# A change to a kernel

A Trainium2 kernel in Tile for eight cores. Each change is traced through the code before it is run; then its result is given, and at the end why.

## The inputs

From the reference program:

~~~python
kernel_name = 'mk_conv_seq_d1_conv_nchw512_d5b107'
_drawn_inputs = setup_float32
def setup_float32(seed: int = 0):
    np.random.seed(seed)
    _w = jnp.asarray
    def _rec_inputs():
        import jax
        import jax.numpy as jnp
        _gk = jax.random.key(0)
        x = 7.22e-05 + 1 * jax.random.normal(jax.random.fold_in(_gk, 1), (16, 512, 32, 32), jnp.float32)
        return x
    x = _rec_inputs()
    def _L0_conv_setup():
        import jax, jax.numpy as jnp
        import numpy as np
        NUM_HEADS = 8
        NUM_GROUPS = 32
        EPS = 1e-05
        def group_norm(x, scale, bias):
            b, c, t = x.shape
            xg = x.reshape(b, NUM_GROUPS, c // NUM_GROUPS, t)
            mean = xg.mean(axis=(2, 3), keepdims=True)
            var = xg.var(axis=(2, 3), keepdims=True)
            xn = ((xg - mean) * jax.lax.rsqrt(var + EPS)).reshape(b, c, t)
            return xn * scale[None, :, None] + bias[None, :, None]
        key = jax.random.key(0)
        ks = jax.random.split(key, 3)
        b, c, h, w = (16, 512, 32, 32)
        x = jax.random.normal(ks[0], (b, c, h, w), dtype=jnp.float32)
        gn_scale = jnp.ones((c,), jnp.float32)
        gn_bias = jnp.zeros((c,), jnp.float32)
        w_qkv = jax.random.normal(ks[1], (3 * c, c), jnp.float32) * c ** (-0.5)
        b_qkv = jnp.zeros((3 * c,), jnp.float32)
        w_proj = jax.random.normal(ks[2], (c, c), jnp.float32) * c ** (-0.5)
        b_proj = jnp.zeros((c,), jnp.float32)
        return {'x': x, 'gn_scale': gn_scale, 'gn_bias': gn_bias, 'w_qkv': w_qkv, 'b_qkv': b_qkv, 'w_proj': w_proj, 'b_proj': b_proj}
    _L0_conv_all = _L0_conv_setup()
    _L0_conv_in = {k: v for k, v in _L0_conv_all.items() if k in ('gn_scale', 'gn_bias', 'w_qkv', 'b_qkv', 'w_proj', 'b_proj', )}
    del _L0_conv_all
    return {
        "x": x,
        "L0_conv_gn_scale": _L0_conv_in["gn_scale"],
        "L0_conv_gn_bias": _L0_conv_in["gn_bias"],
        "L0_conv_w_qkv": _L0_conv_in["w_qkv"],
        "L0_conv_b_qkv": _L0_conv_in["b_qkv"],
        "L0_conv_w_proj": _L0_conv_in["w_proj"],
        "L0_conv_b_proj": _L0_conv_in["b_proj"],
    }
def setup_float32(seed=0):
    import zlib
    import numpy as np
    out = dict(_drawn_inputs(seed))
    spreads = {'L0_conv_gn_scale': (1.0, 0.545),
     'L0_conv_gn_bias': (0.0, 0.1),
     'L0_conv_b_qkv': (0.0, 0.1),
     'L0_conv_b_proj': (0.0, 0.1)}
    factors = {}
    for name, (base, spread) in spreads.items():
        noise = np.random.default_rng([zlib.crc32(name.encode()), seed]).standard_normal(out[name].shape)
        drawn = base * np.exp(spread * noise) if base else spread * noise
        out[name] = jnp.asarray(drawn.astype(out[name].dtype))
    for name, factor in factors.items():
        out[name] = (out[name] * factor).astype(out[name].dtype)
    return out
def setup_inputs():
    return {k: jnp.asarray(v).astype(jnp.bfloat16) for k, v in setup_float32(0).items()}
~~~

## The kernel

This version passes the check below.

~~~python
import numpy as np
import concourse.bass as bass
from concourse import mybir
from concourse.replica_groups import get_cc_xor_peer_info
BF = mybir.dt.bfloat16
F32 = mybir.dt.float32
ALU = mybir.AluOpType
ACT = mybir.ActivationFunctionType
ENG = mybir.EngineType
PSUM = bass.MemoryType.PSUM
NCORE = 8
IMG = 2
C = 512
T = 1024
CT = 4
NT = 8
NP = 4
EPS = 1e-5
ARMS = 512
ROUNDS = [(0, 0, 512), (0, 512, 512), (1, 0, 512), (1, 512, 256), (1, 768, 128), (1, 896, 128)]
def input_shard_spec():
    return {"x": (("core_a", "core_b", "hbm"), None, None, None)}
def kernel(tc, ins, outs):
    nc = tc.nc
    x = ins["x"].rearrange("b c h w -> b c (h w)")
    wqkv, wproj = ins["L0_conv_w_qkv"], ins["L0_conv_w_proj"]
    out = outs[0].rearrange("b c h w -> b c (h w)")
    ident_d = nc.inline_tensor(np.eye(128, dtype=np.float32), name="ident_c")
    grp = np.kron(np.eye(8, dtype=np.float32), np.full((16, 16), 1.0 / 16, np.float32))
    grp_d = nc.inline_tensor(grp, name="grp_c")
    recv = nc.dram_tensor("recv_buf", [NCORE, IMG, C, T], BF)
    import contextlib
    st = contextlib.ExitStack()
    with st:
        const = st.enter_context(tc.tile_pool(name="const", bufs=1))
        raw = st.enter_context(tc.tile_pool(name="raw", bufs=1))
        big = st.enter_context(tc.tile_pool(name="big", bufs=1))
        work = st.enter_context(tc.tile_pool(name="work", bufs=2))
        ppool = st.enter_context(tc.tile_pool(name="pp", bufs=4))
        opool = st.enter_context(tc.tile_pool(name="op", bufs=1))
        ps_s = st.enter_context(tc.tile_pool(name="ps_s", bufs=3, space=PSUM))
        ps_a = st.enter_context(tc.tile_pool(name="ps_a", bufs=1, space=PSUM))
        ps_m = st.enter_context(tc.tile_pool(name="ps_m", bufs=1, space=PSUM))
        cc = st.enter_context(tc.collective(
            replica_groups=[list(range(NCORE))], shared_outs=[recv[:, :, :, :]], sems=len(ROUNDS)))
        st.enter_context(tc.manual_schedule(engines={ENG.PE, ENG.Activation, ENG.DVE}))
        x_sb = [big.tile([128, CT, T], BF, name=f"x{i}") for i in range(IMG)]
        xn = [big.tile([128, CT, T], BF, name=f"xn{i}") for i in range(IMG)]
        wq_raw = raw.tile([128, 12, C], BF, name="wq_raw")
        wp_raw = raw.tile([128, CT, C], BF, name="wp_raw")
        ident_f = raw.tile([128, 128], F32, name="ident_f")
        grp_sb = const.tile([128, 128], F32, name="grp")
        xv = [x[i].rearrange("(ct p) t -> p ct t", p=128) for i in range(IMG)]
        for ct in range(CT):
            nc.sync.dma_start(out=x_sb[0][:, ct, :], in_=xv[0][:, ct, :])
        nc.gpsimd.dma_start(out=ident_f[:], in_=ident_d[:, :])
        wv = wqkv.rearrange("(j two t d) c -> two d t j c", j=NP, two=2, t=3)
        wq_r4 = wq_raw[:].rearrange("p (t j) c -> p t j c", t=3)
        for t in (1, 0, 2):
            for two in range(2):
                nc.gpsimd.dma_start(out=wq_r4[64 * two:64 * two + 64, t], in_=wv[two, :, t])
        nc.sync.dma_start(out=grp_sb[:], in_=grp_d[:, :])
        gam = const.tile([128, CT], BF, name="gam")
        bet = const.tile([128, CT], BF, name="bet")
        nc.sync.dma_start(out=gam[:], in_=ins["L0_conv_gn_scale"].rearrange("(ct p) -> p ct", p=128))
        nc.sync.dma_start(out=bet[:], in_=ins["L0_conv_gn_bias"].rearrange("(ct p) -> p ct", p=128))
        bqk = const.tile([128, 2, NP], BF, name="bqk")
        bq_v = ins["L0_conv_b_qkv"].rearrange("(j two t d) -> two d t j", j=NP, two=2, t=3)
        for two in range(2):
            for t in range(2):
                nc.sync.dma_start(out=bqk[64 * two:64 * two + 64, t, :], in_=bq_v[two, :, t])
        bv_row = const.tile([1, C], BF, name="bv_row")
        nc.sync.dma_start(out=bv_row[:].rearrange("o (h d) -> o h d", d=64),
                          in_=ins["L0_conv_b_qkv"].rearrange("(o h t d) -> t o h d", o=1, t=3, d=64)[2])
        bp = const.tile([128, CT], BF, name="bp")
        nc.sync.dma_start(out=bp[:], in_=ins["L0_conv_b_proj"].rearrange("(ct p) -> p ct", p=128))
        nc.sync.dma_start(out=x_sb[1][:], in_=xv[1])
        nc.sync.dma_start(out=wp_raw[:], in_=wproj.rearrange("(ot p) c -> p ot c", p=128))
        ident = const.tile([128, 128], BF, name="ident")
        nc.vector.tensor_copy(ident[:], ident_f[:])
        ones1 = const.tile([1, 128], BF, name="ones1")
        nc.vector.memset(ones1[:], 1.0)
        mhalf = const.tile([128, CT], F32, name="mhalf")
        nc.gpsimd.memset(mhalf[:], -0.5)
        wT = big.tile([128, CT, 12 * 128], BF, name="wT")
        wpT = big.tile([128, CT, C], BF, name="wpT")
        def w_transposes(src, tile_i, dst, col, evac):
            ps = ps_s.tile([128, CT, 128], BF, tag="s")
            for ct in range(CT):
                nc.tensor.transpose(ps[:, ct, :], src[:, tile_i, ct * 128:ct * 128 + 128], ident[:])
            evac(dst[:, :, col * 128:col * 128 + 128], ps[:])
        def act_copy(o, i):
            nc.scalar.copy(o, i)
        def stats(i, ct, st_t):
            for hf in range(2):
                nc.vector.bn_stats(st_t[:, ct, hf, :], x_sb[i][:, ct, hf * 512:hf * 512 + 512])
        def norm(i, st_t, psum_tile):
            mv = work.tile([128, CT, 2], F32, tag="mv")
            for ct in range(CT):
                nc.vector.bn_aggr(mv[:, ct, :], st_t[:, ct])
            sq = work.tile([128, CT], F32, tag="sq")
            nc.vector.tensor_tensor(sq[:], mv[:, :, 0], mv[:, :, 0], ALU.mult)
            nc.vector.tensor_tensor(mv[:, :, 1], mv[:, :, 1], sq[:], ALU.add)
            nc.tensor.matmul(psum_tile, lhsT=grp_sb[:], rhs=mv[:].rearrange("p a b -> p (a b)"), start=True, stop=True)
            g = work.tile([128, CT, 2], F32, tag="g")
            nc.vector.tensor_copy(g[:].rearrange("p a b -> p (a b)"), psum_tile)
            var = work.tile([128, CT], F32, tag="var")
            nc.vector.tensor_tensor(var[:], g[:, :, 0], g[:, :, 0], ALU.mult)
            nc.vector.tensor_tensor(var[:], g[:, :, 1], var[:], ALU.subtract)
            nc.vector.tensor_scalar(var[:], var[:], EPS, None, ALU.add)
            rstd = work.tile([128, CT], F32, tag="rstd")
            nc.gpsimd.tensor_tensor(rstd[:], var[:], mhalf[:], ALU.pow)
            a = work.tile([128, CT], F32, tag="ga")
            nc.vector.tensor_tensor(a[:], rstd[:], gam[:], ALU.mult)
            b = work.tile([128, CT], F32, tag="gb")
            nc.vector.tensor_tensor(b[:], g[:, :, 0], a[:], ALU.mult)
            nc.vector.tensor_tensor(b[:], bet[:], b[:], ALU.subtract)
            for ct in range(CT):
                nc.vector.tensor_scalar(xn[i][:, ct, :], x_sb[i][:, ct, :], a[:, ct:ct + 1], b[:, ct:ct + 1], ALU.mult, ALU.add)
        st0 = work.tile([128, CT, 2, 6], F32, tag="st")
        for ct in range(CT):
            stats(0, ct, st0)
        for col in (4, 5, 6, 7, 0, 1, 2, 3, 8, 9, 10, 11):
            w_transposes(wq_raw, col, wT, col, act_copy)
        bv_ps = ps_m.tile([128, C], F32, tag="m")
        nc.tensor.matmul(bv_ps[:], lhsT=ones1[:], rhs=bv_row[:], start=True, stop=True)
        bv = const.tile([128, 8, 64], BF, name="bv")
        nc.scalar.copy(bv[:].rearrange("p h d -> p (h d)"), bv_ps[:])
        gps = ps_m.tile([128, C], F32, tag="m")
        norm(0, st0, gps[:, 0:2 * CT])
        q = [big.tile([128, NP, T], BF, name=f"q{i}") for i in range(IMG)]
        k = [big.tile([128, NP, T], BF, name=f"k{i}") for i in range(IMG)]
        vT = [big.tile([128, NT, 8, 66], BF, name=f"v{i}") for i in range(IMG)]
        for i in range(IMG):
            nc.gpsimd.memset(vT[i][:, :, :, 64:65], 1.0)
        def qk_group(i, typ, j, hf, ps, on_act=False):
            col = typ * 4 + j
            for ct in range(CT):
                nc.tensor.matmul(ps, lhsT=wT[:, ct, col * 128:col * 128 + 128],
                                 rhs=xn[i][:, ct, hf * 512:hf * 512 + 512], start=ct == 0, stop=ct == CT - 1)
            dst = (q if typ == 0 else k)[i][:, j, hf * 512:hf * 512 + 512]
            if on_act:
                nc.scalar.activation(dst, ps, ACT.Identity, bias=bqk[:, typ, j:j + 1])
            else:
                nc.vector.tensor_scalar(dst, ps, bqk[:, typ, j:j + 1], None, ALU.add)
        def v_group(i, s, ps):
            for ct in range(CT):
                nc.tensor.matmul(ps, lhsT=xn[i][:, ct, s * 128:s * 128 + 128],
                                 rhs=wT[:, ct, 1024:1536], start=ct == 0, stop=ct == CT - 1)
            nc.vector.tensor_tensor(vT[i][:, s, :, 0:64], ps.rearrange("p (h d) -> p h d", d=64), bv[:], ALU.add)
        rden = const.tile([128, IMG, NT, 8], F32, name="rden")
        order = [(i, tt, j) for i in range(IMG) for tt in range(NT) for j in range(NP)]
        P = {}
        AV = {}
        attn = {}
        stage = {}
        def s_pair(n):
            i, tt, j = order[n]
            tiles = [ps_s.tile([128, NT, 128], F32, tag="s", name="pss") for _ in range(2)]
            for s in range(NT):
                for two in range(2):
                    nc.tensor.matmul(tiles[two][:, s, :],
                                     lhsT=k[i][64 * two:64 * two + 64, j, s * 128:s * 128 + 128],
                                     rhs=q[i][64 * two:64 * two + 64, j, tt * 128:tt * 128 + 128],
                                     start=s % 4 == 0, stop=s % 4 == 3, skip_group_check=True)
            P[n] = []
            for two in range(2):
                p = ppool.tile([128, NT, 128], BF, tag="p")
                nc.scalar.activation(p[:], tiles[two][:], ACT.Exp, scale=0.125)
                P[n].append(p)
        def av_unit(n, two):
            i, tt, j = order[n]
            if j % 2 == 0 and two == 0:
                AV[0] = ps_a.tile([128, 4, 65], F32, tag="av", name="av")
            av = AV[0]
            slot = 2 * (j % 2) + two
            for s in range(NT):
                nc.tensor.matmul(av[:, slot, :], lhsT=P[n][two][:, s, :], rhs=vT[i][:, s, 2 * j + two, 0:65],
                                 start=(slot == 0 and s == 0), stop=(slot == 3 and s == NT - 1), skip_group_check=True)
            if slot == 3:
                if j == 1:
                    attn[(i, tt)] = work.tile([128, 8, 64], BF, tag="attn", name="attn")
                rd = rden[:, i, tt, 2 * j - 2:2 * j + 2]
                nc.vector.reciprocal(rd, av[:, :, 64])
                nc.vector.tensor_tensor(attn[(i, tt)][:, 2 * j - 2:2 * j + 2, :], av[:, :, 0:64],
                                        rd.unsqueeze(2).to_broadcast([128, 4, 64]), ALU.mult)
        attnT = {}
        def tr_task(i, tt):
            ps = ps_m.tile([128, CT, 128], BF, tag="m")
            a = attn.pop((i, tt))[:].rearrange("p h d -> p (h d)")
            for ct in range(CT):
                nc.tensor.transpose(ps[:, ct, :], a[:, ct * 128:ct * 128 + 128], ident[:])
            t = work.tile([128, CT, 128], BF, tag="attnT")
            nc.vector.tensor_copy(t[:], ps[:])
            attnT[(i, tt)] = t
        def proj_task(i, tt):
            t = attnT.pop((i, tt))
            ps = ps_m.tile([128, CT, 128], F32, tag="m")
            for ot in range(CT):
                for ct in range(CT):
                    nc.tensor.matmul(ps[:, ot, :], lhsT=wpT[:, ct, ot * 128:ot * 128 + 128], rhs=t[:, ct, :],
                                     start=(ot == 0 and ct == 0), stop=(ot == CT - 1 and ct == CT - 1), skip_group_check=True)
            r = next(r for r, (ri, c0, n) in enumerate(ROUNDS) if ri == i and c0 <= tt * 128 < c0 + n)
            _, c0, n = ROUNDS[r]
            if tt * 128 == c0:
                stage[r] = opool.tile([128, CT, n], BF, name=f"stage{r}")
            o = stage[r]
            for ot in range(CT):
                nc.vector.scalar_tensor_tensor(o[:, ot, tt * 128 - c0:tt * 128 - c0 + 128], ps[:, ot, :], bp[:, ot:ot + 1],
                                               x_sb[i][:, ot, tt * 128:tt * 128 + 128], ALU.add, ALU.add)
            if tt * 128 + 128 == c0 + n:
                send(r)
        def send(r):
            i, c0, n = ROUNDS[r]
            nc.sync.dma_start(out=out[i].rearrange("(ot p) t -> p ot t", p=128)[:, :, c0:c0 + n], in_=stage[r][:])
            for arm in tc.SwitchCoreId([ENG.Pool, ENG.SP], n=ARMS):
                me = arm.logical % NCORE
                if me:
                    peer = get_cc_xor_peer_info(arm.logical, me, node_id_4=arm.node_id_4)
                    cc.remote_dma(recv[me, i].rearrange("(ot p) t -> p ot t", p=128)[:, :, c0:c0 + n], stage[r][:],
                                  remote_sem=cc.sems[r], pid=peer.peer_pid, routing_id=peer.peer_routing_id,
                                  dma_engine_mask=peer.peer_dma_mask)
                else:
                    inc = sum(bin(get_cc_xor_peer_info(arm.logical + s, s, node_id_4=arm.node_id_4).peer_dma_mask).count("1")
                              for s in range(1, NCORE))
                    src = recv[1:NCORE, i, :, c0:c0 + n]
                    if r == 0:
                        cc.wait_entry_barrier(synchronizes=[recv[:, :, :, :]])
                    cc.wait_inc(cc.sems[r], inc, acquire=[src])
                    dst = out.rearrange("(r i) c t -> r i c t", i=IMG)[1:NCORE, i, :, c0:c0 + n]
                    nc.sync.dma_start(out=dst, in_=src)
        def big_ps():
            return ps_s.tile([128, 512], F32, tag="s", name="pss")[:]
        for j in range(NP):
            for hf in range(2):
                qk_group(0, 1, j, hf, big_ps(), on_act=True)
            qk_group(0, 0, j, 0, big_ps(), on_act=True)
        for s in range(NT):
            v_group(0, s, big_ps())
        def m_ps():
            return ps_m.tile([128, 512], F32, tag="m", name="psm")[:]
        tasks = []
        for col in range(CT):
            tasks.append((2, lambda col=col: w_transposes_m(col)))
        def w_transposes_m(col):
            ps = ps_m.tile([128, CT, 128], BF, tag="m")
            for ct in range(CT):
                nc.tensor.transpose(ps[:, ct, :], wp_raw[:, col, ct * 128:ct * 128 + 128], ident[:])
            nc.vector.tensor_copy(wpT[:, :, col * 128:col * 128 + 128], ps[:])
        st1 = work.tile([128, CT, 2, 6], F32, tag="st")
        def gn1():
            for ct in range(CT):
                stats(1, ct, st1)
            norm(1, st1, m_ps()[:, 0:2 * CT])
        for j in range(NP):
            tasks.append((12, lambda j=j: qk_group(0, 0, j, 1, m_ps())))
        tasks.append((6, gn1))
        for j in range(NP):
            for hf in range(2):
                tasks.append((30, lambda j=j, hf=hf: qk_group(1, 1, j, hf, m_ps())))
            tasks.append((30, lambda j=j: qk_group(1, 0, j, 0, m_ps())))
        for s in range(NT):
            tasks.append((31, lambda s=s: v_group(1, s, m_ps())))
        for j in range(NP):
            tasks.append((46, lambda j=j: qk_group(1, 0, j, 1, m_ps())))
        N = len(order)
        s_pair(0)
        pending = []
        ntask = len(tasks)
        done = 0
        for n in range(N):
            if n + 1 < N:
                s_pair(n + 1)
            av_unit(n, 0)
            i, tt, j = order[n]
            if j == 1 and pending:
                proj_task(*pending.pop(0))
            target = {True: min(ntask - 4, int((n + 1) * (ntask - 4) / 30 + 0.999)),
                      False: min(ntask, ntask - 4 + max(0, (n - 31) // 3))}[n < 31]
            while done < target:
                tasks[done][1]()
                done += 1
            av_unit(n, 1)
            if j == NP - 1:
                tr_task(i, tt)
                pending.append((i, tt))
        while pending:
            proj_task(*pending.pop(0))
~~~

## The check

Each version is built for the chip and then run in the instruction-level simulator with its race detector on. The run must end, and the outputs must be finite and agree with the reference within bounds. A version can fail by a data race, a semaphore race, a deadlock, NaN or inf, wrong values, a read of memory that it has not written, or a refusal by the build. The simulator fills memory that was never written with NaN and refuses most reads of bytes that still belong to an earlier tile. Tile gives a tile its slot at its first write; tiles of one tag take their slots in the order in which the code first writes them, while other ready work may be reordered; a deadlock over slots is found when the kernel is built. The race detector takes semaphore waits and drains, with what follows from them, as order. Queue order serves between TensorE's matmuls and transposes, except in the row-tile case below; on another engine it does not order a compute instruction's write after an earlier compute instruction's read, whatever the distance. It also counts as data races, when nothing orders them, two engines on one PSUM bank and 32-partition quadrant, reads included; two matmuls from different row tiles of one tiling mode into one bank and quadrant; and two Pool instructions in which different Q7 cores both read or both write the same 16 partitions, the cores being counted from each operand's start partition. A wait on an engine's compute instruction covers its earlier compute instructions. Most reads of SBUF or PSUM bytes last written under another tensor's name are refused, padding included.

## Change 1, to the kernel above

~~~diff
--- before.py
+++ after.py
@@ -1,6 +1,8 @@
+import contextlib
 import numpy as np
 import concourse.bass as bass
 from concourse import mybir
+from concourse.masks import make_identity
 from concourse.replica_groups import get_cc_xor_peer_info
 BF = mybir.dt.bfloat16
 F32 = mybir.dt.float32
@@ -17,64 +19,76 @@
 NP = 4
 EPS = 1e-5
 ARMS = 512
-ROUNDS = [(0, 0, 512), (0, 512, 512), (1, 0, 512), (1, 512, 256), (1, 768, 128), (1, 896, 128)]
+ROUNDS = [(0, 0, 512, False), (0, 512, 512, False), (1, 0, 512, False),
+          (1, 512, 256, True), (1, 768, 128, True), (1, 896, 128, True)]
+LO, HI = slice(0, 64), slice(64, 128)
+HALF = (LO, HI)
 def input_shard_spec():
     return {"x": (("core_a", "core_b", "hbm"), None, None, None)}
+def sync_dep():
+    return mybir.DependencyInfo(mybir.DependencyClass.Sync, mybir.DependencyReason.DATA)
 def kernel(tc, ins, outs):
     nc = tc.nc
     x = ins["x"].rearrange("b c h w -> b c (h w)")
     wqkv, wproj = ins["L0_conv_w_qkv"], ins["L0_conv_w_proj"]
     out = outs[0].rearrange("b c h w -> b c (h w)")
-    ident_d = nc.inline_tensor(np.eye(128, dtype=np.float32), name="ident_c")
     grp = np.kron(np.eye(8, dtype=np.float32), np.full((16, 16), 1.0 / 16, np.float32))
     grp_d = nc.inline_tensor(grp, name="grp_c")
     recv = nc.dram_tensor("recv_buf", [NCORE, IMG, C, T], BF)
-    import contextlib
-    st = contextlib.ExitStack()
-    with st:
-        const = st.enter_context(tc.tile_pool(name="const", bufs=1))
-        raw = st.enter_context(tc.tile_pool(name="raw", bufs=1))
-        big = st.enter_context(tc.tile_pool(name="big", bufs=1))
-        work = st.enter_context(tc.tile_pool(name="work", bufs=2))
-        ppool = st.enter_context(tc.tile_pool(name="pp", bufs=4))
-        opool = st.enter_context(tc.tile_pool(name="op", bufs=1))
-        ps_s = st.enter_context(tc.tile_pool(name="ps_s", bufs=3, space=PSUM))
-        ps_a = st.enter_context(tc.tile_pool(name="ps_a", bufs=1, space=PSUM))
-        ps_m = st.enter_context(tc.tile_pool(name="ps_m", bufs=1, space=PSUM))
+    with contextlib.ExitStack() as st:
+        pool = lambda *a, **k: st.enter_context(tc.tile_pool(*a, **k))
+        const = pool(name="const", bufs=1)
+        raw = pool(name="raw", bufs=1)
+        big = pool(name="big", bufs=1)
+        work = pool(name="work", bufs=2)
+        ppool = pool(name="pp", bufs=8)
+        opool = pool(name="op", bufs=1)
+        ps_s = pool(name="ps_s", bufs=2, space=PSUM)
+        ps_1 = pool(name="ps_1", bufs=1, space=PSUM)
+        recv_sb = {r: opool.tile([128, NCORE - 1, CT, n], BF, name=f"recv_sb{r}")
+                   for r, (_, _, n, sb) in enumerate(ROUNDS) if sb}
         cc = st.enter_context(tc.collective(
-            replica_groups=[list(range(NCORE))], shared_outs=[recv[:, :, :, :]], sems=len(ROUNDS)))
+            replica_groups=[list(range(NCORE))],
+            shared_outs=[recv[:, :, :, :]] + [t[:] for t in recv_sb.values()], sems=len(ROUNDS)))
         st.enter_context(tc.manual_schedule(engines={ENG.PE, ENG.Activation, ENG.DVE}))
+        def relay(before, after):
+            nop = nc.gpsimd.nop()
+            tc.add_manual_dep(nop.ins, before.ins.name, sync_dep(), reason="row tiles share a bank")
+            tc.add_manual_dep(after.ins, nop.ins.name, sync_dep(), reason="row tiles share a bank")
         x_sb = [big.tile([128, CT, T], BF, name=f"x{i}") for i in range(IMG)]
         xn = [big.tile([128, CT, T], BF, name=f"xn{i}") for i in range(IMG)]
-        wq_raw = raw.tile([128, 12, C], BF, name="wq_raw")
+        wq_raw = raw.tile([128, NP, 3, C], BF, name="wq_raw")
         wp_raw = raw.tile([128, CT, C], BF, name="wp_raw")
         ident_f = raw.tile([128, 128], F32, name="ident_f")
         grp_sb = const.tile([128, 128], F32, name="grp")
+        gam = const.tile([128, CT], BF, name="gam")
+        bet = const.tile([128, CT], BF, name="bet")
+        bqk = const.tile([128, 2, NP], BF, name="bqk")
+        bv_row = const.tile([1, C], BF, name="bv_row")
+        bp = const.tile([128, CT], BF, name="bp")
         xv = [x[i].rearrange("(ct p) t -> p ct t", p=128) for i in range(IMG)]
+        wv = wqkv.rearrange("(j two t d) c -> j two d t c", j=NP, two=2, t=3)
+        bq_v = ins["L0_conv_b_qkv"].rearrange("(j two t d) -> two d t j", j=NP, two=2, t=3)
+        def load_w(j, eng):
+            for two in range(2):
+                eng.dma_start(out=wq_raw[HALF[two], j], in_=wv[j, two])
+        make_identity(nc, ident_f[:])
         for ct in range(CT):
             nc.sync.dma_start(out=x_sb[0][:, ct, :], in_=xv[0][:, ct, :])
-        nc.gpsimd.dma_start(out=ident_f[:], in_=ident_d[:, :])
-        wv = wqkv.rearrange("(j two t d) c -> two d t j c", j=NP, two=2, t=3)
-        wq_r4 = wq_raw[:].rearrange("p (t j) c -> p t j c", t=3)
-        for t in (1, 0, 2):
-            for two in range(2):
-                nc.gpsimd.dma_start(out=wq_r4[64 * two:64 * two + 64, t], in_=wv[two, :, t])
+        load_w(0, nc.scalar)
+        load_w(1, nc.scalar)
         nc.sync.dma_start(out=grp_sb[:], in_=grp_d[:, :])
-        gam = const.tile([128, CT], BF, name="gam")
-        bet = const.tile([128, CT], BF, name="bet")
         nc.sync.dma_start(out=gam[:], in_=ins["L0_conv_gn_scale"].rearrange("(ct p) -> p ct", p=128))
         nc.sync.dma_start(out=bet[:], in_=ins["L0_conv_gn_bias"].rearrange("(ct p) -> p ct", p=128))
-        bqk = const.tile([128, 2, NP], BF, name="bqk")
-        bq_v = ins["L0_conv_b_qkv"].rearrange("(j two t d) -> two d t j", j=NP, two=2, t=3)
         for two in range(2):
             for t in range(2):
-                nc.sync.dma_start(out=bqk[64 * two:64 * two + 64, t, :], in_=bq_v[two, :, t])
-        bv_row = const.tile([1, C], BF, name="bv_row")
+                nc.sync.dma_start(out=bqk[HALF[two], t, :], in_=bq_v[two, :, t])
         nc.sync.dma_start(out=bv_row[:].rearrange("o (h d) -> o h d", d=64),
                           in_=ins["L0_conv_b_qkv"].rearrange("(o h t d) -> t o h d", o=1, t=3, d=64)[2])
-        bp = const.tile([128, CT], BF, name="bp")
+        load_w(2, nc.sync)
+        load_w(3, nc.sync)
+        nc.sync.dma_start(out=x_sb[1][:], in_=xv[1])
         nc.sync.dma_start(out=bp[:], in_=ins["L0_conv_b_proj"].rearrange("(ct p) -> p ct", p=128))
-        nc.sync.dma_start(out=x_sb[1][:], in_=xv[1])
         nc.sync.dma_start(out=wp_raw[:], in_=wproj.rearrange("(ot p) c -> p ot c", p=128))
         ident = const.tile([128, 128], BF, name="ident")
         nc.vector.tensor_copy(ident[:], ident_f[:])
@@ -82,207 +96,301 @@
         nc.vector.memset(ones1[:], 1.0)
         mhalf = const.tile([128, CT], F32, name="mhalf")
         nc.gpsimd.memset(mhalf[:], -0.5)
-        wT = big.tile([128, CT, 12 * 128], BF, name="wT")
+        wT = big.tile([128, CT, NP, 3, 128], BF, name="wT")
         wpT = big.tile([128, CT, C], BF, name="wpT")
-        def w_transposes(src, tile_i, dst, col, evac):
-            ps = ps_s.tile([128, CT, 128], BF, tag="s")
-            for ct in range(CT):
-                nc.tensor.transpose(ps[:, ct, :], src[:, tile_i, ct * 128:ct * 128 + 128], ident[:])
-            evac(dst[:, :, col * 128:col * 128 + 128], ps[:])
-        def act_copy(o, i):
-            nc.scalar.copy(o, i)
-        def stats(i, ct, st_t):
-            for hf in range(2):
-                nc.vector.bn_stats(st_t[:, ct, hf, :], x_sb[i][:, ct, hf * 512:hf * 512 + 512])
-        def norm(i, st_t, psum_tile):
-            mv = work.tile([128, CT, 2], F32, tag="mv")
-            for ct in range(CT):
-                nc.vector.bn_aggr(mv[:, ct, :], st_t[:, ct])
-            sq = work.tile([128, CT], F32, tag="sq")
-            nc.vector.tensor_tensor(sq[:], mv[:, :, 0], mv[:, :, 0], ALU.mult)
-            nc.vector.tensor_tensor(mv[:, :, 1], mv[:, :, 1], sq[:], ALU.add)
+        def norm(i, mv, psum_tile):
+            sq = work.tile([128, CT], F32, tag="sq", name="sq")
             nc.tensor.matmul(psum_tile, lhsT=grp_sb[:], rhs=mv[:].rearrange("p a b -> p (a b)"), start=True, stop=True)
-            g = work.tile([128, CT, 2], F32, tag="g")
+            g = work.tile([128, CT, 2], F32, tag="g", name="g")
             nc.vector.tensor_copy(g[:].rearrange("p a b -> p (a b)"), psum_tile)
-            var = work.tile([128, CT], F32, tag="var")
-            nc.vector.tensor_tensor(var[:], g[:, :, 0], g[:, :, 0], ALU.mult)
-            nc.vector.tensor_tensor(var[:], g[:, :, 1], var[:], ALU.subtract)
-            nc.vector.tensor_scalar(var[:], var[:], EPS, None, ALU.add)
-            rstd = work.tile([128, CT], F32, tag="rstd")
+            var = work.tile([128, CT], F32, tag="var", name="var")
+            nc.vector.tensor_tensor(sq[:], g[:, :, 0], g[:, :, 0], ALU.mult)
+            nc.vector.scalar_tensor_tensor(var[:], g[:, :, 1], EPS, sq[:], ALU.add, ALU.subtract)
+            rstd = work.tile([128, CT], F32, tag="rstd", name="rstd")
             nc.gpsimd.tensor_tensor(rstd[:], var[:], mhalf[:], ALU.pow)
-            a = work.tile([128, CT], F32, tag="ga")
+            a = work.tile([128, CT], F32, tag="ga", name="ga")
             nc.vector.tensor_tensor(a[:], rstd[:], gam[:], ALU.mult)
-            b = work.tile([128, CT], F32, tag="gb")
+            b = work.tile([128, CT], F32, tag="gb", name="gb")
             nc.vector.tensor_tensor(b[:], g[:, :, 0], a[:], ALU.mult)
             nc.vector.tensor_tensor(b[:], bet[:], b[:], ALU.subtract)
             for ct in range(CT):
                 nc.vector.tensor_scalar(xn[i][:, ct, :], x_sb[i][:, ct, :], a[:, ct:ct + 1], b[:, ct:ct + 1], ALU.mult, ALU.add)
-        st0 = work.tile([128, CT, 2, 6], F32, tag="st")
-        for ct in range(CT):
+        def stats(i, ct, st_t):
+            for hf in range(2):
+                nc.vector.bn_stats(st_t[:, ct, hf, :], x_sb[i][:, ct, hf * 512:hf * 512 + 512])
+        def moments(mv, st_t, cts):
+            for ct in cts:
+                nc.vector.bn_aggr(mv[:, ct, :], st_t[:, ct])
+            n = len(cts)
+            sq = work.tile([128, CT], F32, tag="sq0", name="sq0")
+            nc.vector.tensor_tensor(sq[:, 0:n], mv[:, 0:n, 0], mv[:, 0:n, 0], ALU.mult)
+            nc.vector.tensor_tensor(mv[:, 0:n, 1], mv[:, 0:n, 1], sq[:, 0:n], ALU.add)
+        def w_tr_wide(j):
+            ps = ps_s.tile([128, 3, CT, 128], BF, tag="s", name="ps_w")
+            for t in (1, 0, 2):
+                for ct in range(CT):
+                    nc.tensor.transpose(ps[:, t, ct, :], wq_raw[:, j, t, ct * 128:ct * 128 + 128], ident[:])
+            nc.scalar.copy(wT[:, :, j].rearrange("p ct t o -> p t ct o"), ps[:])
+        mv0 = work.tile([128, CT, 2], F32, tag="mv", name="mv0")
+        st0 = work.tile([128, CT, 2, 6], F32, tag="st", name="st0")
+        for ct in range(CT - 1):
             stats(0, ct, st0)
-        for col in (4, 5, 6, 7, 0, 1, 2, 3, 8, 9, 10, 11):
-            w_transposes(wq_raw, col, wT, col, act_copy)
-        bv_ps = ps_m.tile([128, C], F32, tag="m")
+        junk = work.tile([128, T], BF, tag="junk", name="junk")
+        nc.scalar.activation(junk[:], x_sb[0][:, 3, :], ACT.Square, scale=1.0 / 32, accum_out=mv0[:, 3, 1:2])
+        nc.scalar.activation(junk[:], x_sb[0][:, 3, :], ACT.Identity, scale=1.0 / 1024, accum_out=mv0[:, 3, 0:1])
+        moments(mv0, st0, range(3))
+        w_tr_wide(0)
+        gps = ps_1.tile([128, C], F32, tag="m0", name="gps")
+        norm(0, mv0, gps[:, 0:2 * CT])
+        w_tr_wide(1)
+        bv_ps = ps_1.tile([128, C], F32, tag="m1", name="bv_ps")
         nc.tensor.matmul(bv_ps[:], lhsT=ones1[:], rhs=bv_row[:], start=True, stop=True)
         bv = const.tile([128, 8, 64], BF, name="bv")
         nc.scalar.copy(bv[:].rearrange("p h d -> p (h d)"), bv_ps[:])
-        gps = ps_m.tile([128, C], F32, tag="m")
-        norm(0, st0, gps[:, 0:2 * CT])
         q = [big.tile([128, NP, T], BF, name=f"q{i}") for i in range(IMG)]
         k = [big.tile([128, NP, T], BF, name=f"k{i}") for i in range(IMG)]
         vT = [big.tile([128, NT, 8, 66], BF, name=f"v{i}") for i in range(IMG)]
         for i in range(IMG):
             nc.gpsimd.memset(vT[i][:, :, :, 64:65], 1.0)
-        def qk_group(i, typ, j, hf, ps, on_act=False):
-            col = typ * 4 + j
-            for ct in range(CT):
-                nc.tensor.matmul(ps, lhsT=wT[:, ct, col * 128:col * 128 + 128],
-                                 rhs=xn[i][:, ct, hf * 512:hf * 512 + 512], start=ct == 0, stop=ct == CT - 1)
-            dst = (q if typ == 0 else k)[i][:, j, hf * 512:hf * 512 + 512]
-            if on_act:
-                nc.scalar.activation(dst, ps, ACT.Identity, bias=bqk[:, typ, j:j + 1])
-            else:
-                nc.vector.tensor_scalar(dst, ps, bqk[:, typ, j:j + 1], None, ALU.add)
-        def v_group(i, s, ps):
-            for ct in range(CT):
-                nc.tensor.matmul(ps, lhsT=xn[i][:, ct, s * 128:s * 128 + 128],
-                                 rhs=wT[:, ct, 1024:1536], start=ct == 0, stop=ct == CT - 1)
-            nc.vector.tensor_tensor(vT[i][:, s, :, 0:64], ps.rearrange("p (h d) -> p h d", d=64), bv[:], ALU.add)
+        attn = [big.tile([128, NT, 8, 64], BF, name=f"attn{i}") for i in range(IMG)]
         rden = const.tile([128, IMG, NT, 8], F32, name="rden")
-        order = [(i, tt, j) for i in range(IMG) for tt in range(NT) for j in range(NP)]
-        P = {}
-        AV = {}
-        attn = {}
+        def m_pair(shape, dt=F32):
+            return [ps_1.tile(shape, dt, tag=f"m{u}", name=f"m{u}_ps") for u in range(2)]
+        def swap_phase(ps, steps, ph, state):
+            mm = None
+            lists = [list(steps(u, ps[u])) for u in range(2)]
+            n = len(lists[0])
+            for idx in range(n):
+                for hf in range(2):
+                    u = hf ^ ph
+                    o, lhsT, rhs = lists[u][idx]
+                    mm = nc.tensor.matmul(o, lhsT=lhsT[HALF[hf]], rhs=rhs[HALF[hf]], start=(ph == 0 and idx == 0),
+                                          stop=(ph == 1 and idx == n - 1), skip_group_check=True)
+                    if ph == 1 and idx == 0 and hf == 0:
+                        relay(state["last"], mm)
+            state["last"] = mm
+        def swap_task(shape, steps, evac, get=None):
+            state = {}
+            def p1():
+                state["ps"] = get() if get else m_pair(shape)
+                swap_phase(state["ps"], steps, 0, state)
+            def p2():
+                swap_phase(state["ps"], steps, 1, state)
+                for u in range(2):
+                    evac(u, state["ps"][u])
+            return [p1, p2]
+        def qk_task(i, typ, j, act=(), get=None):
+            def steps(u, ps):
+                for ct in range(CT):
+                    yield ps[:], wT[:, ct, j, typ, :], xn[i][:, ct, u * 512:u * 512 + 512]
+            def evac(u, ps):
+                dst = (q, k)[typ][i][:, j, u * 512:u * 512 + 512]
+                if u in act:
+                    nc.scalar.activation(dst, ps[:], ACT.Identity, bias=bqk[:, typ, j:j + 1])
+                else:
+                    nc.vector.tensor_scalar(dst, ps[:], bqk[:, typ, j:j + 1], None, ALU.add)
+            return swap_task([128, 512], steps, evac, get)
+        def v_task(i, j):
+            def steps(u, ps):
+                for s in range(4):
+                    for ct in range(CT):
+                        yield ps[:, s, :], xn[i][:, ct, (4 * u + s) * 128:(4 * u + s) * 128 + 128], wT[:, ct, j, 2, :]
+            def evac(u, ps):
+                nc.vector.tensor_tensor(vT[i][:, 4 * u:4 * u + 4, 2 * j:2 * j + 2, 0:64],
+                                        ps[:].rearrange("p s (h d) -> p s h d", d=64),
+                                        bv[:, 2 * j:2 * j + 2, :].unsqueeze(1).to_broadcast([128, 4, 2, 64]), ALU.add)
+            return swap_task([128, 4, 128], steps, evac)
+        def w_task(srcs, dst):
+            def p1():
+                n = len(srcs)
+                ps = m_pair([128, n, CT, 64], BF)
+                for a, src in enumerate(srcs):
+                    for ct in range(CT):
+                        for u in range(2):
+                            nc.tensor.transpose(ps[u][:, a, ct, :], src[HALF[u], ct * 128:ct * 128 + 128], ident[HALF[u], HALF[u]])
+                for u in range(2):
+                    nc.vector.tensor_copy(dst(u), ps[u][:])
+            return [p1]
+        st1 = work.tile([128, CT, 2, 6], F32, tag="st", name="st1")
+        mv1 = work.tile([128, CT, 2], F32, tag="mv", name="mv1")
+        def gn1_end():
+            moments(mv1, st1, range(4))
+            g1 = ps_1.tile([128, C], F32, tag="m0", name="gps1")
+            norm(1, mv1, g1[:, 0:2 * CT])
         stage = {}
-        def s_pair(n):
-            i, tt, j = order[n]
-            tiles = [ps_s.tile([128, NT, 128], F32, tag="s", name="pss") for _ in range(2)]
-            for s in range(NT):
-                for two in range(2):
-                    nc.tensor.matmul(tiles[two][:, s, :],
-                                     lhsT=k[i][64 * two:64 * two + 64, j, s * 128:s * 128 + 128],
-                                     rhs=q[i][64 * two:64 * two + 64, j, tt * 128:tt * 128 + 128],
-                                     start=s % 4 == 0, stop=s % 4 == 3, skip_group_check=True)
-            P[n] = []
-            for two in range(2):
-                p = ppool.tile([128, NT, 128], BF, tag="p")
-                nc.scalar.activation(p[:], tiles[two][:], ACT.Exp, scale=0.125)
-                P[n].append(p)
-        def av_unit(n, two):
-            i, tt, j = order[n]
-            if j % 2 == 0 and two == 0:
-                AV[0] = ps_a.tile([128, 4, 65], F32, tag="av", name="av")
-            av = AV[0]
-            slot = 2 * (j % 2) + two
-            for s in range(NT):
-                nc.tensor.matmul(av[:, slot, :], lhsT=P[n][two][:, s, :], rhs=vT[i][:, s, 2 * j + two, 0:65],
-                                 start=(slot == 0 and s == 0), stop=(slot == 3 and s == NT - 1), skip_group_check=True)
-            if slot == 3:
-                if j == 1:
-                    attn[(i, tt)] = work.tile([128, 8, 64], BF, tag="attn", name="attn")
-                rd = rden[:, i, tt, 2 * j - 2:2 * j + 2]
-                nc.vector.reciprocal(rd, av[:, :, 64])
-                nc.vector.tensor_tensor(attn[(i, tt)][:, 2 * j - 2:2 * j + 2, :], av[:, :, 0:64],
-                                        rd.unsqueeze(2).to_broadcast([128, 4, 64]), ALU.mult)
         attnT = {}
-        def tr_task(i, tt):
-            ps = ps_m.tile([128, CT, 128], BF, tag="m")
-            a = attn.pop((i, tt))[:].rearrange("p h d -> p (h d)")
-            for ct in range(CT):
-                nc.tensor.transpose(ps[:, ct, :], a[:, ct * 128:ct * 128 + 128], ident[:])
-            t = work.tile([128, CT, 128], BF, tag="attnT")
-            nc.vector.tensor_copy(t[:], ps[:])
-            attnT[(i, tt)] = t
-        def proj_task(i, tt):
-            t = attnT.pop((i, tt))
-            ps = ps_m.tile([128, CT, 128], F32, tag="m")
-            for ot in range(CT):
+        def proj_tasks(i, tt):
+            def tr():
+                ps = m_pair([128, CT, 64], BF)
+                a = attn[i][:, tt].rearrange("p h d -> p (h d)")
                 for ct in range(CT):
-                    nc.tensor.matmul(ps[:, ot, :], lhsT=wpT[:, ct, ot * 128:ot * 128 + 128], rhs=t[:, ct, :],
-                                     start=(ot == 0 and ct == 0), stop=(ot == CT - 1 and ct == CT - 1), skip_group_check=True)
-            r = next(r for r, (ri, c0, n) in enumerate(ROUNDS) if ri == i and c0 <= tt * 128 < c0 + n)
-            _, c0, n = ROUNDS[r]
-            if tt * 128 == c0:
-                stage[r] = opool.tile([128, CT, n], BF, name=f"stage{r}")
-            o = stage[r]
-            for ot in range(CT):
-                nc.vector.scalar_tensor_tensor(o[:, ot, tt * 128 - c0:tt * 128 - c0 + 128], ps[:, ot, :], bp[:, ot:ot + 1],
-                                               x_sb[i][:, ot, tt * 128:tt * 128 + 128], ALU.add, ALU.add)
-            if tt * 128 + 128 == c0 + n:
-                send(r)
+                    for u in range(2):
+                        nc.tensor.transpose(ps[u][:, ct, :], a[HALF[u], ct * 128:ct * 128 + 128], ident[HALF[u], HALF[u]])
+                t = work.tile([128, CT, 128], BF, tag="attnT", name="attnT")
+                for u in range(2):
+                    nc.vector.tensor_copy(t[:, :, HALF[u]], ps[u][:])
+                attnT[(i, tt)] = t
+            def steps(u, ps):
+                t = attnT[(i, tt)]
+                for o in range(2):
+                    for ct in range(CT):
+                        yield ps[:, o, :], wpT[:, ct, (2 * u + o) * 128:(2 * u + o) * 128 + 128], t[:, ct, :]
+            r = next(r for r, (ri, c0, n, _) in enumerate(ROUNDS) if ri == i and c0 <= tt * 128 < c0 + n)
+            _, c0, n, _ = ROUNDS[r]
+            def evac(u, ps):
+                if r not in stage:
+                    stage[r] = opool.tile([128, CT, n], BF, name=f"stage{r}")
+                for o in range(2):
+                    ot = 2 * u + o
+                    nc.vector.scalar_tensor_tensor(stage[r][:, ot, tt * 128 - c0:tt * 128 - c0 + 128], ps[:, o, :],
+                                                   bp[:, ot:ot + 1], x_sb[i][:, ot, tt * 128:tt * 128 + 128], ALU.add, ALU.add)
+                if u == 1 and tt * 128 + 128 == c0 + n:
+                    send(r)
+            return [tr] + swap_task([128, 2, 128], steps, evac)
         def send(r):
-            i, c0, n = ROUNDS[r]
+            i, c0, n, sb = ROUNDS[r]
             nc.sync.dma_start(out=out[i].rearrange("(ot p) t -> p ot t", p=128)[:, :, c0:c0 + n], in_=stage[r][:])
             for arm in tc.SwitchCoreId([ENG.Pool, ENG.SP], n=ARMS):
                 me = arm.logical % NCORE
                 if me:
                     peer = get_cc_xor_peer_info(arm.logical, me, node_id_4=arm.node_id_4)
-                    cc.remote_dma(recv[me, i].rearrange("(ot p) t -> p ot t", p=128)[:, :, c0:c0 + n], stage[r][:],
-                                  remote_sem=cc.sems[r], pid=peer.peer_pid, routing_id=peer.peer_routing_id,
-                                  dma_engine_mask=peer.peer_dma_mask)
+                    dst = recv_sb[r][:, me - 1] if sb else recv[me, i].rearrange("(ot p) t -> p ot t", p=128)[:, :, c0:c0 + n]
+                    cc.remote_dma(dst, stage[r][:], remote_sem=cc.sems[r], pid=peer.peer_pid,
+                                  routing_id=peer.peer_routing_id, dma_engine_mask=peer.peer_dma_mask)
+                    continue
+                inc = sum(bin(get_cc_xor_peer_info(arm.logical + s, s, node_id_4=arm.node_id_4).peer_dma_mask).count("1")
+                          for s in range(1, NCORE))
+                if r == 0:
+                    cc.wait_entry_barrier(synchronizes=[recv[:, :, :, :]])
+                if sb:
+                    cc.wait_inc(cc.sems[r], inc, acquire=[recv_sb[r][:]])
+                    for s in range(1, NCORE):
+                        nc.sync.dma_start(out=out[IMG * s + i].rearrange("(ot p) t -> p ot t", p=128)[:, :, c0:c0 + n],
+                                          in_=recv_sb[r][:, s - 1])
                 else:
-                    inc = sum(bin(get_cc_xor_peer_info(arm.logical + s, s, node_id_4=arm.node_id_4).peer_dma_mask).count("1")
-                              for s in range(1, NCORE))
                     src = recv[1:NCORE, i, :, c0:c0 + n]
-                    if r == 0:
-                        cc.wait_entry_barrier(synchronizes=[recv[:, :, :, :]])
                     cc.wait_inc(cc.sems[r], inc, acquire=[src])
-                    dst = out.rearrange("(r i) c t -> r i c t", i=IMG)[1:NCORE, i, :, c0:c0 + n]
-                    nc.sync.dma_start(out=dst, in_=src)
-        def big_ps():
-            return ps_s.tile([128, 512], F32, tag="s", name="pss")[:]
+                    nc.sync.dma_start(out=out.rearrange("(r i) c t -> r i c t", i=IMG)[1:NCORE, i, :, c0:c0 + n], in_=src)
+        order = [(0, j, tt, h) for j in range(NP) for tt in range(NT) for h in range(2)]
+        order += [(1, j, tt, h) for j in range(NP) for tt in range(4) for h in range(2)]
+        order += [(1, j, tt, h) for tt in range(4, NT) for j in range(NP) for h in range(2)]
+        N = len(order)
+        P = {}
+        AV = {}
+        avlast = {}
+        def s_phase(m):
+            i, j, tt, h = order[m]
+            ps = ps_s.tile([128, 2, 4, 128], F32, tag="s", name="s_ps")
+            for s in range(4):
+                for u in range(2):
+                    nc.tensor.matmul(ps[:, u, s, :], lhsT=k[i][HALF[u], j, (4 * h + s) * 128:(4 * h + s) * 128 + 128],
+                                     rhs=q[i][HALF[u], j, tt * 128:tt * 128 + 128], start=s == 0, stop=s == 3, skip_group_check=True)
+            P[m] = ppool.tile([128, 2, 4, 128], BF, tag="p", name="p")
+            nc.scalar.activation(P[m][:], ps[:], ACT.Exp, scale=0.125)
+        def av_phase(m, typ, second):
+            i, j, tt, h = order[m]
+            g = (m // 2) % 2
+            if m % 4 == 0 and not second:
+                AV[0] = [ps_1.tile([128, 2, 65], F32, tag=f"av{u}", name=f"av{u}_ps") for u in range(2)]
+            mm = None
+            for s in range(4):
+                for hf in range(2):
+                    u = hf ^ typ
+                    mm = nc.tensor.matmul(AV[0][u][:, g, :], lhsT=P[m][HALF[hf], u, s, :], rhs=vT[i][HALF[hf], 4 * h + s, 2 * j + u, 0:65],
+                                          start=(m % 4 == 0 and not second and s == 0), stop=(m % 4 == 3 and second and s == 3),
+                                          skip_group_check=True)
+                    if second and s == 0 and hf == 0:
+                        relay(avlast["mm"], mm)
+            avlast["mm"] = mm
+            if m % 4 == 3 and second:
+                for u in range(2):
+                    i0, j0, t0, _ = order[m - 3]
+                    if j0 == j:
+                        rd = rden[:, i, t0:t0 + 2, 2 * j + u]
+                        dst = attn[i][:, t0:t0 + 2, 2 * j + u, :]
+                    else:
+                        rd = rden[:, i, tt, 2 * j0 + u:2 * j0 + u + 3:2]
+                        dst = attn[i][:, tt, 2 * j0 + u:2 * j0 + u + 3:2, :]
+                    nc.vector.reciprocal(rd, AV[0][u][:, :, 64])
+                    nc.vector.tensor_tensor(dst, AV[0][u][:, :, 0:64], rd.unsqueeze(2).to_broadcast([128, 2, 64]), ALU.mult)
+        tasks = []
+        def add(rel, dl, costs, phases):
+            tasks.append([rel, dl, list(zip(costs, phases))])
+        QK, VV, PR = [1060, 1060], [1060, 1060], [140, 530, 530]
+        add(0, 8, [400], w_task([wq_raw[:, 2, t] for t in range(3)], lambda u: wT[:, :, 2, :, HALF[u]].rearrange("p ct t o -> p t ct o")))
+        add(0, 12, [400], w_task([wq_raw[:, 3, t] for t in range(3)], lambda u: wT[:, :, 3, :, HALF[u]].rearrange("p ct t o -> p t ct o")))
+        for ct in range(CT):
+            add(2, 20, [0], [lambda ct=ct: stats(1, ct, st1)])
+        for j in range(1, NP):
+            add(0, 16 * j - 6, QK, qk_task(0, 1, j))
+            add(0, 16 * j - 4, QK, qk_task(0, 0, j))
+            add(0, 16 * j - 2, VV, v_task(0, j))
+        add(0, 40, [100], [gn1_end])
+        add(0, 44, [530], w_task([wp_raw[:, t] for t in range(CT)], lambda u: wpT[:, :, :].rearrange("p ct (t o) -> p t ct o", o=128)[:, :, :, HALF[u]]))
         for j in range(NP):
-            for hf in range(2):
-                qk_group(0, 1, j, hf, big_ps(), on_act=True)
-            qk_group(0, 0, j, 0, big_ps(), on_act=True)
-        for s in range(NT):
-            v_group(0, s, big_ps())
-        def m_ps():
-            return ps_m.tile([128, 512], F32, tag="m", name="psm")[:]
-        tasks = []
-        for col in range(CT):
-            tasks.append((2, lambda col=col: w_transposes_m(col)))
-        def w_transposes_m(col):
-            ps = ps_m.tile([128, CT, 128], BF, tag="m")
-            for ct in range(CT):
-                nc.tensor.transpose(ps[:, ct, :], wp_raw[:, col, ct * 128:ct * 128 + 128], ident[:])
-            nc.vector.tensor_copy(wpT[:, :, col * 128:col * 128 + 128], ps[:])
-        st1 = work.tile([128, CT, 2, 6], F32, tag="st")
-        def gn1():
-            for ct in range(CT):
-                stats(1, ct, st1)
-            norm(1, st1, m_ps()[:, 0:2 * CT])
-        for j in range(NP):
-            tasks.append((12, lambda j=j: qk_group(0, 0, j, 1, m_ps())))
-        tasks.append((6, gn1))
-        for j in range(NP):
-            for hf in range(2):
-                tasks.append((30, lambda j=j, hf=hf: qk_group(1, 1, j, hf, m_ps())))
-            tasks.append((30, lambda j=j: qk_group(1, 0, j, 0, m_ps())))
-        for s in range(NT):
-            tasks.append((31, lambda s=s: v_group(1, s, m_ps())))
-        for j in range(NP):
-            tasks.append((46, lambda j=j: qk_group(1, 0, j, 1, m_ps())))
-        N = len(order)
-        s_pair(0)
-        pending = []
-        ntask = len(tasks)
-        done = 0
-        for n in range(N):
-            if n + 1 < N:
-                s_pair(n + 1)
-            av_unit(n, 0)
-            i, tt, j = order[n]
-            if j == 1 and pending:
-                proj_task(*pending.pop(0))
-            target = {True: min(ntask - 4, int((n + 1) * (ntask - 4) / 30 + 0.999)),
-                      False: min(ntask, ntask - 4 + max(0, (n - 31) // 3))}[n < 31]
-            while done < target:
-                tasks[done][1]()
-                done += 1
-            av_unit(n, 1)
-            if j == NP - 1:
-                tr_task(i, tt)
-                pending.append((i, tt))
-        while pending:
-            proj_task(*pending.pop(0))
+            add(0, 60 + 8 * j - 6, QK, qk_task(1, 1, j))
+            add(0, 60 + 8 * j - 4, QK, qk_task(1, 0, j))
+            add(0, 60 + 8 * j - 2, VV, v_task(1, j))
+        for i in range(IMG):
+            for tt in range(NT):
+                ready = max(m for m, o in enumerate(order) if o[0] == i and o[2] == tt)
+                ready = ready | 3
+                add(ready + 2, (66 + 6 * tt) if i == 0 else ready + 8, PR, proj_tasks(i, tt))
+        tasks.sort(key=lambda t: t[1])
+        credit = [0.0]
+        def background(m):
+            rem = tot = 0.0
+            rate = 0.0
+            for rel, dl, ph in tasks:
+                tot += sum(c for c, _ in ph)
+                rate = max(rate, tot / max(1.0, dl - m))
+            rate = max(rate, tot / max(1, N - m))
+            credit[0] = min(credit[0] + rate, 2500)
+        def one_phase(m):
+            for t in tasks:
+                if t[0] <= m or m >= N:
+                    c, f = t[2][0]
+                    if credit[0] < c * 0.5:
+                        return False
+                    if current[0] is not None and current[0] is not t:
+                        continue
+                    f()
+                    credit[0] -= c
+                    t[2].pop(0)
+                    current[0] = t if t[2] else None
+                    if not t[2]:
+                        tasks.remove(t)
+                    return True
+                if current[0] is t:
+                    return False
+            return False
+        current = [None]
+        def s_banks():
+            t = ps_s.tile([128, 2, 512], F32, tag="s", name="qs")
+            return [t[:, 0], t[:, 1]]
+        kt = qk_task(0, 1, 0, act=(0,))
+        qt = qk_task(0, 0, 0, act=(0,), get=s_banks)
+        vt = v_task(0, 0)
+        kt[0](), qt[0](), kt[1](), qt[1]()
+        s_phase(0)
+        vt[0]()
+        s_phase(1)
+        vt[1]()
+        for m in range(N):
+            background(m)
+            t1, t2 = (0, 1) if m % 2 == 0 else (1, 0)
+            first, last = m % 4 == 0, m % 4 == 3
+            if first and m + 2 < N:
+                s_phase(m + 2)
+            av_phase(m, t1, False)
+            if first:
+                one_phase(m)
+            elif m + 2 < N:
+                s_phase(m + 2)
+            av_phase(m, t2, True)
+            for _ in range(2):
+                if not one_phase(m):
+                    break
+        credit[0] = 1e9
+        while tasks:
+            one_phase(N + 10)
~~~

### Trace

1. The diff, in order.
- Imports: `make_identity`; `ROUNDS` gains a flag, True for rounds 3-5; `HALF` and `sync_dep`.
- Pools: `ppool` 8 slots, `ps_s` 2, `ps_1` with tags m0, m1, av0, av1; `recv_sb` SBUF tiles join `shared_outs`.
- `relay`: a Pool nop between two matmuls.
- Loads: `wq_raw` is [128,4,3,512], partly loaded from `nc.scalar`.
- Statistics: ct 3 of image 0 moves to ScalarE through `accum_out`.
- qkv, projection and AV matmuls are split into 64-row halves, in two phases.
- `send`: rounds 3-5 land in SBUF.
- `order` has 128 items; a credit scheduler runs the tasks.

2. PSUM space. `ps_w` is 3·4·128·2 = 3072 B, `s_ps` 2·4·128·4 = 4096 B, `qs` 4096 B: two banks each, times 2 slots, is 4 banks. m0, m1, av0 and av1 take one each (largest 2048 B). The total is exactly 8.

3. SBUF bytes per partition. big: x 16384, xn 16384, wT 12288, wpT 4096, q and k 32768, vT 16896, attn 16384 = 115200. raw 16896. `ppool` 8·2048 = 16384. Stages 16384. `recv_sb` 56·(256+128+128) = 28672. work about 7040, const about 3744. The sum is about 204320 B against about 208 KiB, leaving over 8 KiB.

4. Do row tiles collide in `s_phase`? `ps[:, u, s, :]` with `HALF[u]` puts rows 0-63 in the first bank and rows 64-127 in the second. Each bank sees one row tile, and `start=s == 0` clears that bank once.

5. `av_phase` by hand. m=0 has types (0,1): first, half 0 goes to AV[0][0] and half 1 to AV[0][1]; second, they cross. m=1 has (1,0): its first phase keeps the crossed mapping, so only the second switches. m=3 ends on type 0 and m=4 begins on type 0, on a new tile. Each switch meets `relay(avlast["mm"], mm)`: the nop waits on the last matmul of the first phase, and `mm` waits on the nop. The other half's first matmul stands behind `mm` in the same PE queue, and the wait covers all earlier PE instructions. Both cross writes are ordered.

6. Is the nop a false completion signal? The Trainium skill's PSUM page warns that a nop following a matmul on the same queue can increment early. Here the nop sits on Pool and carries its own Sync dependency on the matmul, whose update fires at completion. Both `add_manual_dep` calls put the later instruction first, which is consistent; the direction inside the builder is not printed.

7. Accumulation bits. In AV, `start` is set only at m%4==0, first phase, s=0, once per bank; slot g=1 then finds clear bits and overwrites. In `swap_phase`, `ph == 0 and idx == 0` clears each of the two banks once. For `v_task`, s=1..3 overwrite, then phase 1 adds the other 64 rows. The sums cover all K.

8. Can another task take m0/m1 between p1 and p2? `current[0] = t if t[2] else None`, and other tasks hit `continue`. `gn1_end` therefore also runs only between tasks. In the prologue `kt` holds m0/m1 while `qt` uses `s_banks`, and `vt` starts after `kt[1]()`. No slot cycle appears.

9. Is the scheduler in time, or does `s_phase(16)` at m=14 read unwritten k? At m=0 the binding rate is 49550/82 = 604. w2 runs at m=0 (credit 204). m=1: 811, k1 phase 1, leaving -249. m=3: about 961, k1 phase 2. m=5: w3, then q1 phase 1. m=7: q1 phase 2. m=9 and 10: v1. Needs are m=14 for k and q, m=16 for v. The weight halves precede their users (deadlines 8 and 12 against 26 and 42).

10. Middle and end. The stats tasks cost 0 and run at m=11-12, well before `gn1_end` (deadline 40), which sorts before image 1's tasks (54 onward). Image 1, j: k at 54+8j, q 56+8j, v 58+8j; read at m=62+8j and 64+8j. The lag is at most a phase or two at some 600 credit per step, inside the six to eight steps of slack. Projection release is `ready + 2`, with `ready | 3` being the AV evacuation. The last has 129 > N and is drained by `one_phase(N + 10)`. Round 2 could be sent before round 1, since deadlines 99-103 interleave with 102 and 108; semaphores are per round, so this is harmless.

11. Attention indices. m=0..3: t0=0, tt=1, j equal, so `t0:t0 + 2` matches g=0,1. m=96..99: tt=4, j=0 then 1, so `2*j0+u:2*j0+u+3:2` gives heads u and u+2. At j0=2, u=1 the slice 5:8:2 gives 5 and 7. All shapes are [128,2] and [128,2,64].

12. Statistics. Square with scale 1/32 sums x²/1024; Identity with 1/1024 sums the mean. `moments(..., range(3))` squares only columns 0-2, so column 3 is already E[x²]. Every column of `mv0` is written before the group matmul. `var` = (g1 + EPS) - sq is right.

13. Transposes. `src[HALF[u]]` with `ident[HALF[u], HALF[u]]` gives [128,64] in `ps[u]`, an even unit-step count; the copy lands in `HALF[u]` of wT or wpT. The layout `wT[:, ct, j, t, o]` agrees with `wq_raw[64*two+d, j, t]`. Operands are bf16 to bf16.

14. `qt`'s `qs` tile is evacuated by ScalarE for u=0 and VectorE for u=1: separate banks. AV tiles are read by VectorE only, and the next AV tile's first matmul waits for that release.

15. Exchange. Sender `me` writes `recv_sb[r][:, me - 1]`; core 0 reads slot s-1 into `out[IMG * s + i]`, matching. `wait_inc(..., acquire=[recv_sb[r][:]])` precedes those reads, with the same mask count as before. Suspicion: `wait_entry_barrier(synchronizes=[recv[:, :, :, :]])` does not name `recv_sb`. The tiles are in `shared_outs` before entry, have unique names in a bufs=1 pool, and no local instruction touches them earlier. How the collective treats an unlisted SBUF destination is not printed, and the Trainium skill does not say.

16. Pool blocking: if Pool waits in a core-0 arm, later nops queue behind it. Peers' sends need no later work of core 0, so this delays without a cycle.

17. Weighing: no certain fault was found. The riskiest accesses are the cross-half matmuls on one bank, closed by `relay(state["last"], mm)` and `relay(avlast["mm"], mm)`, and the remote writes into `recv_sb`, closed by `wait_inc` with its acquire. The forecast is a pass, with the unlisted barrier range as the residual doubt.

Verdict before the run: it passes the check (chance of passing: 70 in 100).

### Result

The version passed the check.

## Why change 1 passed

A near version deadlocked:

~~~text
concourse.bass_interp.DeadlockException: Deadlock detected!
Tile m0_ps_5101 (needed by I-5103, InstMatmult from kernel.py::228) is waiting for a slot of tag 'm0' of pool 'ps_1' (bufs=1); all of that tag's slots are held by m0_ps_5046.
If the tiles on a line above must be live at the same time, raise bufs= for their tag or give some of them another tag.
Core 0, ins I-5104, InstMatmult from kernel.py::228 deadlocked waiting for instruction I-5103, InstMatmult from kernel.py::228 to start in instruction I-5104
Core 0, ins I-5105, InstMatmult from kernel.py::228 deadlocked waiting for instruction I-5103, InstMatmult from kernel.py::228 to start in instruction I-5105
[cut]
~~~

From that version to this one:

~~~diff
--- before.py
+++ after.py
@@ -353,5 +353,5 @@
                     if credit[0] < c * 0.5:
                         return False
-                    if t is not tasks[0] and current[0] is not None and current[0] is not t:
+                    if current[0] is not None and current[0] is not t:
                         continue
                     f()
~~~

The easiest break was the one slot each of tags `m0` and `m1`. `swap_task` allocates the pair in p1 and evacuates only in p2, so a second task starting in between writes a new `m0` tile that needs a slot freed only by a p2 issued later. PE follows code order (`manual_schedule`), hence a cycle. The code closes it with `if current[0] is not None and current[0] is not t:` followed by `continue`, and with `current[0] = t if t[2] else None`.

The near version added `t is not tasks[0] and`, which exempts the head of the deadline-sorted list. The list also holds unreleased tasks, so a head that becomes releasable while another task stands between phases could start, and `current[0]` was overwritten. The message shows this: `m0_ps_5101` waits while `m0_ps_5046` holds the only slot, and both names come from `m_pair`. A likely pair: projection (0,7), deadline 108, in progress when projection (1,0), deadline 99, is released at m=93; the message does not name the tasks.

The deciding rule comes from the code (one slot, issue order) and the message.

On a chip. No chip run of this version is shown, and a pass in the simulator leaves that open.

The trace in hindsight. Step 8 decided it: it quotes `current[0] = t if t[2] else None` and the `continue`, which is the exclusion the near version lacked. Step 17 does not rank this risk.

Step 9 is false in "m=5: w3, then q1 phase 1". Credit after k1 phase 2 at m=3 is about -99; m=4 adds 47030/78 = 603, giving 504, above half of 400, so w3 runs at m=4. Only q1 phase 1 runs at m=5.

Step 10's "at most a phase or two" was not recounted. Step 15 rested on left-out collective behaviour. Step 16 rested on a guess: `cc.wait_inc` by default holds no engine. The pass settles, for the simulator, the barrier range that omits `recv_sb` and the direction of `add_manual_dep`.

To carry over. Where a scheduler interleaves multi-phase tasks over a one-slot tag, check that no task, the list's head included, can start between another task's allocating phase and its releasing phase.
